# A change to a kernel

A Trainium2 kernel in raw Bass. Each change is traced through the code before it is run; then its result is given, and at the end why.

## The inputs

From the reference program:

~~~python
kernel_name = 'mk_decoder_preln_d1_seqx_r4_7ee32b'
~~~

The reference program's inputs, by name, type and shape:

~~~text
x: float32 [8, 512, 256]
ctx_1024: float32 [8, 512, 256]
L0_attn_Wq: float32 [16, 256, 16]
L0_attn_bq: float32 [16, 16]
L0_attn_Wk: float32 [16, 256, 16]
L0_attn_bk: float32 [16, 16]
L0_attn_Wv: float32 [16, 256, 16]
L0_attn_bv: float32 [16, 16]
L0_attn_Wo: float32 [256, 256]
L0_attn_bo: float32 [256]
L0_xattn_Wq: float32 [256, 256]
L0_xattn_bq: float32 [256]
L0_xattn_Wk: float32 [256, 256]
L0_xattn_bk: float32 [256]
L0_xattn_Wv: float32 [256, 256]
L0_xattn_bv: float32 [256]
L0_ffn_ln1_scale: float32 [256]
L0_ffn_ln1_shift: float32 [256]
L0_ffn_wq: float32 [256, 256]
L0_ffn_wk: float32 [256, 256]
L0_ffn_wv: float32 [256, 256]
L0_ffn_wo: float32 [256, 256]
L0_ffn_bo: float32 [256]
L0_ffn_ln2_scale: float32 [256]
L0_ffn_ln2_shift: float32 [256]
L0_ffn_gate_w: float32 [256, 8]
L0_ffn_w1: float32 [8, 256, 512]
L0_ffn_w2: float32 [8, 256, 512]
L0_ffn_w3: float32 [8, 512, 256]
~~~

## The kernel

This version passes the check below. Parts that the changes do not touch are left out, as marked.

~~~python
import math
from collections import Counter
from contextlib import ExitStack
import concourse.bass as bass
from concourse import mybir
ALU = mybir.AluOpType
ACT = mybir.ActivationFunctionType
AX_X = mybir.AxisListType.X
F32 = mybir.dt.float32
F32R = mybir.dt.float32r
BF16 = mybir.dt.bfloat16
I32 = mybir.dt.int32
U32 = mybir.dt.uint32
P = 128
NSEQ = 8
SEQ = 512
D = 256
KC = D // P
TT = SEQ // P
NT = NSEQ * TT
H = 16
DK = D // H
HG = 4
# ... lines 24 to 30 stand in the diff
MT = (2 * NSEQ * SEQ + E_N * (P - 1)) // P
REGION = NT * P + P
PAD_TILE = E_N * REGION
# ... lines 34 to 37 left out
class Memory:
    def __init__(self, nc, start, end):
        self.nc, self.start, self.at, self.end = nc, start, start, end
    def take(self, name, shape, dt=F32):
        at = self.at
        self.at += -(-math.prod(shape[1:]) * BYTES[dt] // 32) * 32
        assert self.at <= self.end, (name, self.at - self.end)
        return self.nc.alloc_sbuf_tensor_at(name, shape, dt, offset=at)
    def part(self, size):
        self.at += size
        assert self.at <= self.end
# ... lines 49 to 51 left out
def wait(eng, sem, value):
    if not (isinstance(value, int) and value <= 0):
        eng.wait_ge(sem, value)
def wait_apart(eng, sem, value, passed):
    eng.wait_ge(sem, value)
    eng.sem_inc(passed, 1)
SPLIT = ((0, 0), (0, 1), (1, 0))
PRO, FIRST, MID, LAST, DRAIN, TAIL = -1, 0, 1, NSEQ - 1, NSEQ, NSEQ + 1
def kind_of(c):
    return {-1: PRO, 0: FIRST, NSEQ - 1: LAST, NSEQ: DRAIN, NSEQ + 1: TAIL}.get(c, MID)
def each_body(eng, emit, last=NSEQ):
    for c in range(-1, last + 1):
        emit(c, kind_of(c), c % 2)
def runs(kind, off):
    at = {PRO: -1, FIRST: 0, MID: 2, LAST: NSEQ - 1, DRAIN: NSEQ, TAIL: NSEQ + 1}[kind] + off
    return 0 <= at < NSEQ
class Turns:
    def __init__(self, hooks, last=NSEQ):
        self.turn, taken = {}, Counter()
        for c in range(-1, last + 1):
            for at in sorted(hooks):
                for name, off, bank in hooks[at]:
                    if bank is not None and 0 <= c + off < NSEQ:
                        self.turn[c, name] = taken[bank]
                        taken[bank] += 1
    def before(self, c, name):
# ... lines 78 to 96 stand in the diff
    (0, 4): [("mt3", -1, 1)],
    (0, 6): [("stats0", 1, None)],
    (0, 8): [("norm1", 1, None)],
# ... lines 100 to 157 left out
FFN_HOOKS = {at: ROUTE_HOOKS.get(at, []) + ATT_HOOKS.get(at, []) for at in sorted({*ATT_HOOKS, *ROUTE_HOOKS})}
FFN_LAST = NSEQ + 1
# ... lines 160 to 163 left out
LAG_ACT, LAG_SPLIT, LAG_STORE = 0, 1, 4
def attention_phase(nc, mem, rest, consts, x_sb, k_rows, values, name, w, x_dram=None, y_sb=None, out_dram=None, route=None):
    first = x_dram is not None
# ... lines 167 to 173 stand in the diff
            return mem.take(f"{name}_{n}", shape, dt)
        def sb(n, shape, dt=F32):
            return rest.take(f"{name}_{n}", shape, dt)
# ... lines 177 to 180 left out
        def pair(n, shape):
            return [early(f"{n}_{part}", shape, F32R) for part in ("hi", "lo")]
        w_parts = [pair(n, [P, KC, D]) for n in ("wq", "wk", "wv")]
# ... lines 184 to 187 left out
            ln_scale, ln_shift = sb("ln_scale", [P, KC]), sb("ln_shift", [P, KC])
        stats, mv = sb("stats", [P, TT, 6]), sb("mv", [P, TT, 2])
        var_eps, rstd = sb("var_eps", [P, TT]), sb("rstd", [P, TT])
# ... lines 191 to 197 stand in the diff
        rest_both = sb("rest32", [P, 2, SEQ])
        rest32 = [rest_both[:, i, :] for i in range(2)]
        maxes = [sb(f"maxes{i}", [P, HG, TT]) for i in range(2)]
        max_parts = sb("max_parts", [P, P], BF16)
        max_rows = sb("max_rows", [2 * HG * TT, P], BF16)
        ctx_raw = sb("ctx_raw", [P, SEQ])
        bv_wide = ctx_raw[:, 0:KC * P].rearrange("p (c n) -> p c n", c=KC)
        sums = sb("sums", [P, TT, HG])
        w_loaded = [probs[0][:, n * KC * D:(n + 1) * KC * D].rearrange("p (c n) -> p c n", c=KC) for n in range(3)]
        ctx_t = hn[:].rearrange("p t d -> p (t d)").rearrange("p (c n) -> p c n", c=KC)
        row_ps = [ctx.enter_context(nc.psum_tensor(f"{name}_row{i}", [P, SEQ], F32)) for i in range(ROW_BANKS)]
        key_ps = [ctx.enter_context(nc.psum_tensor(f"{name}_key{i}", [P, SEQ], F32)) for i in range(2)]
        ctx_ps = ctx.enter_context(nc.psum_tensor(f"{name}_ctx", [P, SEQ], F32))
        misc_ps = [ctx.enter_context(nc.psum_tensor(f"{name}_misc{i}", [P, SEQ], F32)) for i in range(2)]
        weights_in, consts_in = sem("weights_in"), sem("consts_in")
        x_in = [sem(f"x_in{i}") for i in range(2)] if first else None
        setup_done, ones_done = sem("setup_done"), sem("ones_done")
# ... lines 215 to 217 left out
        parts_out = [[sem(f"parts_out{i}{half}") for half in range(2)] for i in range(2)]
        rows_in = [sem(f"rows_in{g}") for g in range(NG)]
        row_scores, row_max = sem("row_scores"), sem("row_max")
        max_steps, max_out = sem("max_steps"), [sem(f"max_out{i}") for i in range(2)]
        max_in = [sem(f"max_in{g}") for g in range(NG)]
        key_scores, exp_done, mask_done = sem("key_scores"), sem("exp_done"), sem("mask_done")
        pv_done, ctx_out, sums_done = sem("pv_done"), sem("ctx_out"), sem("sums_done")
# ... lines 225 to 230 stand in the diff
        bias_copied = None if first else sem("bias_copied")
        fold_steps = sem("fold_steps")
        BIAS_FULL, BIAS_DONE, FOLD_FULL = (0, 1, 2) if first else (1, 2, 3)
        stream_done, stream_out = (None, None) if first else (sem("stream_done"), sem("stream_out"))
        if not first:
# ... lines 236 to 258 left out
            def write_pads(eng, experts):
                eng.wait_ge(pads_made, 2)
                eng.wait_ge(pads_done, 1)
                for e in experts:
                    at = eng.value_load(pad_at[0:1, e:e + 1], min_val=0, max_val=PAD_TILE - P)
                    eng.dma_start(sorted_dram[bass.ds(at, P), :], pad_row).then_inc(pads_out, 16)
        def slots(c, kind):
            for g in range(NG):
                row = (c, g) if runs(kind, 0) else None
# ... lines 268 to 277 left out
        def late_hooks(c, kind, g, at, lag, flush=True):
# ... lines 279 to 289 left out
        with nc.Block() as block:
            @block.sync
            def _(sp):
                def load_x(c, parity):
                    sp.dma_start(x_sb[:, tiles(c), :],
                                 x_dram[bass.ds(c, 1), :, :].rearrange("o (t p) d -> p (o t) d", p=P)).then_inc(x_in[parity], 16)
                def load_column(dst, src):
                    sp.dma_start(dst, src, allow_slow_non_contiguous=True).then_inc(consts_in, 16)
                if first:
                    load_x(0, 0)
                    load_head_weights(sp, 2)
                    for n, src in enumerate((w["bq"], w["bk"], w["bv"])):
# ... lines 302 to 305 left out
                        load_column(dst[:], src.rearrange("(c p) -> p c", p=P))
                    sp.dma_start(gate[:], w["gate_w"].rearrange("(c p) n -> p c n", p=P)).then_inc(consts_in, 16)
                sp.dma_start(wo[:], w["wo"].rearrange("(c p) n -> p c n", p=P)).then_inc(consts_in, 16)
# ... lines 309 to 324 stand in the diff
                            wait(sp, x_in[b % 2], b // 2 * 16)
                            load_x(b, b % 2)
                    for g, row, key, pv in slots(c, kind):
                        for step in range(NU):
                            for job, b, bank, turn in hooks(c, kind, g, step):
                                if job == "out":
                                    sp.wait_ge(stream_done, (b + 1) * 2)
                                    sp.dma_start(out_dram[b * SEQ:(b + 1) * SEQ, :].rearrange("(t p) d -> p t d", p=P),
# ... lines 333 to 336 left out
                                elif job[:2] == "mt":
                                    mg = int(job[2])
# ... lines 339 to 346 stand in the diff
                        if g < 2 and runs(kind, 0):
                            load_rows(c, g + 2, parity)
                        if g >= 2 and runs(kind, 1):
                            load_rows(c + 1, g - 2, 1 - parity)
                        for job, b, bank, turn in late_hooks(c, kind, g, NU, LAG_STORE, flush=False):
                            if job in PARTS:
                                store_parts(b, PARTS.index(job), 1 - parity)
                each_body(sp, body, last)
                if not first:
                    sp.wait_ge(pads_made, 2)
                    sp.dma_start(sorted_dram[PAD_TILE:PAD_TILE + P, :], pad_row).then_inc(pads_out, 16)
                    sp.dma_start(out_dram[NT * P:(NT + 1) * P, :], pad_row[:, 0:D]).then_inc(pads_out, 16)
# ... lines 359 to 390 stand in the diff
                        wait(pe, ctx_out, c * NG + g)
                    pe.wait_ge(mask_done, (c * NG + g) * TT + (kt + 1))
                    p = probs[g % 2][:, PT_OFF[kt]:PT_OFF[kt + 1]].rearrange("p (h n) -> p h n", h=HG)
                    for h in range(HG):
                        mm = pe.matmul(ctx_ps[VCOLS * h:VCOLS * (h + 1), kt * P:SEQ], values[parity][:, kt, g * HG + h, :],
                                       p[:, h, :], start=(kt == 0), stop=(kt == TT - 1), skip_group_check=True)
                    if kt == TT - 1:
                        mm.then_inc(pv_done, 1)
                def transposes(out, pieces, sem_):
                    for k, piece in enumerate(pieces):
                        mm = pe.transpose(out[:, k * P:(k + 1) * P], piece, ident[:])
                    mm.then_inc(sem_, 1)
                def split_product(out, lhs, rhs, sem_=None):
                    for kc in range(KC):
                        for a, b in SPLIT:
                            mm = pe.matmul(out, lhs(kc, a), rhs(kc, b), start=(kc == 0 and a == b), stop=(kc == KC - 1 and a == 1),
                                           skip_group_check=True)
                    if sem_ is not None:
                        mm.then_inc(sem_, 1)
                def product(out, lhs, rhs, sem_=None):
                    for kc in range(KC):
                        mm = pe.matmul(out, lhs(kc), rhs(kc), start=(kc == 0), stop=(kc == KC - 1), skip_group_check=True)
# ... lines 413 to 420 stand in the diff
                            product(ctx_ps[:, 0:D], lambda kc: bv_wide[:, kc, :], lambda kc: wo[:, kc, :], fold_steps)
# ... lines 422 to 429 stand in the diff
                                pv(*pvg, PV_AT[step], parity if g == 3 else 1 - parity)
                            for job, b, bank, turn in hooks(c, kind, g, step):
# ... lines 432 to 434 left out
                                wait(pe, misc_free[bank], turn)
# ... lines 436 to 439 left out
                                elif job == "gt0":
                                    pe.wait_ge(misc_free[1], turns.before(c, "rt1") + 1)
                                    for t in range(TT):
                                        for kc in range(KC):
                                            mm = pe.matmul(out[:, t * E_N:(t + 1) * E_N], route_ht(kc)[:, t * P:(t + 1) * P], gate[:, kc, :],
                                                           start=(kc == 0), stop=(kc == KC - 1), skip_group_check=True)
                                    mm.then_inc(full, 1)
                                elif job == "cn0":
# ... lines 448 to 451 left out
                                    for t in range(TT):
                                        for at in range(t + 1, TT + 1):
                                            mm = pe.matmul(out[:, at * E_N:(at + 1) * E_N], ones_bf[:], chosen[:, t, :], start=False,
                                                           stop=(t == TT - 1), skip_group_check=True)
                                    mm.then_inc(full, 1)
                                elif job[:2] == "ut":
                                    pe.wait_ge(ctx_out, b * NG + (k + 1))
                                    transposes(out, [ctx_raw[:, t * P:(t + 1) * P] for t in range(TT)], full)
                                elif job[:2] == "mt":
                                    pe.wait_ge(max_steps, (b * NG + (k + 1)) * 2)
                                    pe.transpose(out[:].bitcast(BF16)[:, 0:P], max_parts[:], ident_bf[:]).then_inc(full, 1)
# ... lines 463 to 485 left out
                if not first:
                    pe.wait_ge(weights_in, W_ALL)
                    pe.wait_ge(consts_in, C_ALL)
                    for n in range(3):
                        for k in range(KC):
                            for kc in range(KC):
                                mm = pe.matmul(ctx_ps[:, n * KC + k:n * KC + k + 1], w_loaded[n][:, kc, k * P:(k + 1) * P],
# ... lines 493 to 496 left out
            def _(act):
# ... lines 498 to 513 left out
                def exp_unit(c, g, u):
                    kt, heads = KEY_UNITS[u]
                    n = SEQ - kt * P
                    if u == 0:
                        wait(act, pv_done, c * NG + (g - 1))
                    act.wait_ge(key_scores, (c * NG + g) * NU + (u + 1))
                    at = PT_OFF[kt] + heads[0] * n
                    act.activation(probs[g % 2][:, at:at + len(heads) * n], key_ps[(u + g) % 2][:, 0:len(heads) * n],
                                   ACT.Exp, scale=DK ** -0.5).then_inc(exp_done, 1)
                def body(c, kind, parity):
                    for g, row, key, pvg in slots(c, kind):
                        for step in range(NU):
                            if key:
                                exp_unit(*key, step)
                            for job, b, bank, turn in late_hooks(c, kind, g, step, LAG_ACT):
                                if job in ("nm0", "nm1"):
                                    act.wait_ge(root_done, (b + 1) * 2)
                                    for t in (0, 1) if job == "nm0" else (2, 3):
                                        row = rows_of(b)[:, t, 0:D]
# ... lines 533 to 542 left out
                                if job[:2] == "rt":
                                    act.wait_ge(low_done, min(c + 1, NSEQ) * 4)
                                    act.activation(route_ht(k)[:], src[:], ACT.Identity, scale=ln2_scale[:, k:k + 1],
                                                   bias=ln2_shift[:, k:k + 1]).then_inc(free, 1)
                                elif job[:2] == "mt":
                                    act.activation(max_rows[:], src[:].bitcast(BF16)[0:2 * HG * TT, 0:P], ACT.Copy).then_inc(free, 1)
                                elif job[:2] == "ht":
                                    act.activation(ht[0][:, k, :], src[:], ACT.Copy).then_inc(ht_high, 1)
                                elif job[0] == "v":
                                    act.activation(values[1 - parity][:, 2 * k:2 * k + 2, :, 0:DK],
# ... lines 553 to 555 left out
                                else:
# ... lines 557 to 559 left out
                                    act.activation(parts[j][:, 0, :], src[:], ACT.Identity, bias=bias[:, j % 2, k:k + 1]).then_inc(part_high, 1)
                        if pvg:
                            pc, pg = pvg
                            act.wait_ge(pv_done, pc * NG + (pg + 1))
# ... lines 564 to 566 left out
                def load_expert(e):
                    act.dma_start(route["hidden"][:, e].bitcast(F32), split_dram[e]).then_inc(expert_in, 16)
                def load_experts(c, g):
# ... lines 570 to 576 stand in the diff
                        act.wait_ge(key_scores, NSEQ * NG * NU)
                        load_expert(2)
                        load_expert(6)
                    if (c, g) == (NSEQ, 2):
                        act.wait_ge(pv_done, NSEQ * NG)
                        for e in (3, 4, 7):
                            load_expert(e)
                    if (c, g) == (NSEQ, 3):
# ... lines 585 to 590 left out
            def _(dve):
# ... lines 592 to 607 left out
                def ln_stats_end(b, n):
                    base = b * LN_ALL + n * 4
                    wait_apart(dve, ln_steps, base + 1, passed["dve"])
# ... lines 611 to 620 left out
                def split(b, bank, turn, j):
                    dve.wait_ge(part_high, b * 4 + (j + 1))
                    wait(dve, low_done, b * 4 + (j - 1))
                    dve.scalar_tensor_tensor(out=rest32[j % 2][:], in0=misc_ps[bank][:], scalar=bias[:, j % 2, j // 2:j // 2 + 1],
                                             in1=parts[j][:, 0, :], op0=ALU.add, op1=ALU.subtract).then_inc(misc_free[bank], 1)
                def max_to_parts(b, g):
# ... lines 627 to 633 stand in the diff
                def off_two(c, b):
                    return b == c - 2
                def route_job(c, b, job):
# ... lines 637 to 639 left out
                    def after_apart(step):
                        wait_apart(dve, route_steps, reached(b, step), passed["dve"])
# ... lines 642 to 648 left out
                    elif job == "rs2":
# ... lines 650 to 654 left out
                        wait(dve, rows_normed, b * 2)
# ... lines 656 to 661 left out
                    elif job == "top":
                        wait_apart(dve, misc_free[0], turns.before(c, "gt0") + 1, passed["dve"])
# ... lines 664 to 720 left out
                def make_table():
# ... lines 722 to 735 left out
                    dve.wait_ge(route_steps, reached(NSEQ - 1, "row_of"))
# ... lines 737 to 762 left out
                def body(c, kind, parity):
                    for g, row, key, pvg in slots(c, kind):
                        if kind == PRO and g == 1:
# ... lines 766 to 778 left out
                                dve.wait_ge(bias_copied, 1)
                            dve.tensor_copy(bv_wide, bias[:, 2, :].unsqueeze(2).to_broadcast([P, KC, P])).then_inc(fold_steps, 1)
                        if kind == PRO and g == 3:
# ... lines 782 to 794 stand in the diff
                                elif job[:2] == "ht":
                                    k = int(job[2])
                                    dve.wait_ge(ht_high, b * 2 + (k + 1))
                                    dve.tensor_tensor(ht[1][:, k, :], misc_ps[bank][:], ht[0][:, k, :], ALU.subtract).then_inc(misc_free[bank], 1)
                            for job, b, bank, turn in hooks(c, kind, g, step):
# ... lines 800 to 804 left out
                                elif job == "stats0":
                                    if first:
                                        wait_apart(dve, x_in[0], 16, passed["dve"])
                                    ln_stats(b, 0, xt)
                                elif job == "stats1":
                                    if first:
                                        wait_apart(dve, x_in[b % 2], (b // 2 + 1) * 16, passed["dve"])
# ... lines 812 to 821 left out
                                elif job[:2] == "ut":
# ... lines 823 to 825 left out
                                    dve.reciprocal(sums[:], src[:, :, :, DK]).then_inc(sums_done, 1)
                                    dve.wait_ge(sums_done, b * NG + (k + 1))
                                    dve.tensor_tensor(
                                        ctx_tok[:, :, k * HG * DK:(k + 1) * HG * DK].rearrange("p t (h n) -> p t h n", h=HG),
                                        src[:, :, :, 0:DK], sums[:].unsqueeze(3).to_broadcast([P, TT, HG, DK]),
# ... lines 831 to 844 left out
                each_body(dve, body, last)
                if not first:
# ... lines 847 to 856 stand in the diff
                    pool.wait_ge(made, 2)
                    pool.affine_select(out=before_bf[:], in_=before_bf[:], compare_op=ALU.is_ge, fill=0.0, base=-1,
# ... lines 859 to 863 left out
                def route_job(c, b, job):
                    if job == "root":
                        wait_apart(pool, route_steps, reached(b, "var"), passed["pool"])
                        pool.tensor_tensor(rroot[:], rvar[:], minus_half[:].to_broadcast([P, TT]), ALU.pow).then_inc(root_done, 1)
                        pool.wait_ge(root_done, b * 2 + 1)
                        pool.tensor_tensor(rneg[:], rneg[:], rroot[:], ALU.mult).then_inc(root_done, 1)
                    elif job[:3] == "put":
                        n = int(job[3])
                        if n == 0:
                            pool.wait_ge(rows_normed, (b + 1) * 2)
                            pool.wait_ge(made, MADE_ALL)
                            wait_apart(pool, route_steps, reached(b, "row_of"), passed["pool"])
# ... lines 876 to 878 left out
                def make_pads():
                    pool.wait_ge(misc_free[0], turns.before(NSEQ, "ut3") + 1)
# ... lines 881 to 883 left out
                def body(c, kind, parity):
                    for g, row, key, pvg in slots(c, kind):
                        if (c, g) == (NSEQ + 1, 1):
                            make_pads()
                        for step in range(NU):
                            if key:
                                kc_, kg = key
                                for kt in range(TT):
                                    if step == KEY_DONE[kt] - 1:
                                        wait_apart(pool, exp_done, (kc_ * NG + kg) * NU + KEY_DONE[kt], passed["pool"])
                                        p = probs[kg % 2][:, PT_OFF[kt]:PT_OFF[kt + 1]].rearrange("p (h n) -> p h n", h=HG)[:, :, 0:P]
                                        pool.affine_select(out=p, in_=p, compare_op=ALU.is_ge, fill=0.0, base=0,
                                                           pattern=[[0, HG], [1, P]], channel_multiplier=-1).then_inc(mask_done, 1)
                            for job, b, bank, turn in hooks(c, kind, g, step):
                                if not first and b == c - 2:
                                    route_job(c, b, job)
                                elif job == "norm1":
                                    pool.wait_ge(ln_steps, b * LN_ALL + 3)
                                    pool.tensor_tensor(rstd[:], var_eps[:], minus_half[:].to_broadcast([P, TT]), ALU.pow).then_inc(rstd_done, 1)
# ... lines 903 to 905 left out
                                elif job == "norm2" and kind != PRO:
# ... lines 907 to 909 left out
                                    pool.tensor_tensor(dst, hn[:], rstd[:].unsqueeze(2).to_broadcast([P, TT, D]), ALU.mult).then_inc(norm_done, 1)
                                elif job == "norm3" and not first:
# ... lines 912 to 916 left out
                                    pool.tensor_tensor(var2[:], var2[:], eps[:].to_broadcast([P, TT]), ALU.add).then_inc(rstd_done, 1)
# ... lines 918 to 940 left out
def make_constants(nc, ctx, mem):
    ident, ident_bf, neg_mask = mem.take("ident", [P, P]), mem.take("ident_bf", [P, P], BF16), mem.take("neg_mask", [P, P], BF16)
    minus_half, eps = mem.take("minus_half", [P, 1]), mem.take("eps", [P, 1])
    filled = ctx.enter_context(nc.semaphore("filled"))
    passed = {e: ctx.enter_context(nc.semaphore(f"passed_{e}")) for e in ("sp", "dve", "pool", "act")}
# ... lines 946 to 959 left out
    neg_mask = neg_mask[:].unsqueeze(1).to_broadcast([P, HG, P])
# ... lines 961 to 977 left out
def cross_phase(nc, mem, rest, consts, x_sb, y_sb, w, ctx_dram, past_sems, w_hidden, split_dram):
    ident, minus_half = consts["ident"], consts["minus_half"]
    with ExitStack() as ctx:
        def sb(n, shape, dt=F32):
            return small.take(f"cross_{n}", shape, dt)
        def early(n, shape, dt=F32):
            return mem.take(f"cross_{n}", shape, dt)
        mem, small = mem.again(), rest.again()
        def psum(n, count):
            return [ctx.enter_context(nc.psum_tensor(f"cross_{n}{i}", [P, SEQ], F32)) for i in range(count)]
        def sem(n):
            return ctx.enter_context(nc.semaphore(f"cross_{n}"))
        def pair(n, shape):
# ... lines 991 to 1002 left out
        values = [pair(f"values{i}", [P, TT, D]) for i in range(2)]
        row_max, minus_max = sb("row_max", [P, 2]), sb("minus_max", [P, 2])
# ... lines 1005 to 1016 left out
        passed = consts["passed"]["dve"]
# ... lines 1018 to 1035 left out
        with nc.Block() as block:
# ... lines 1037 to 1068 left out
            def _(pe):
                pe.wait_ge(weights_in, W_ALL)
                for rows, out in zip(w_rows, (misc_ps[0], misc_ps[1], score_ps[0])):
                    for kc in range(KC):
                        for ec in range(KC):
                            mm = pe.transpose(out[:, (kc * KC + ec) * P:(kc * KC + ec + 1) * P],
# ... lines 1075 to 1265 left out
class Spare:
    def __init__(self, tensor):
        self.flat, self.at = tensor[:].rearrange("p t d -> p (t d)"), 0
    def take(self, a, b):
        self.at += a * b
        assert self.at <= NT * ROW
        return self.flat[:, self.at - a * b:self.at].rearrange("p (a b) -> p a b", a=a)
# ... lines 1273 to 1288 left out
def expert_phase(nc, mem, consts, y_sb, w3, route, sorted_dram, result_dram, out_dram):
# ... lines 1290 to 1293 left out
    with ExitStack() as ctx:
# ... lines 1295 to 1299 left out
        def psum(n, count):
            return [ctx.enter_context(nc.psum_tensor(f"expert_{n}{i}", [P, HID], F32)) for i in range(count)]
        def sem(n):
            return ctx.enter_context(nc.semaphore(f"expert_{n}"))
        meta = [mem.take(f"expert_meta{i}", [P, ROW - D]) for i in range(4)]
        rows, rows_t32, hidden_t = two(1, D), two(KC, P), two(HC, P)
        silu, hidden, result = two(1, HID), two(1, HID), two(1, D)
        rows, silu, hidden, result = ([b[:, 0] for b in bufs] for bufs in (rows, silu, hidden, result))
        rows_t = [sb(f"rows_t_{part}", [P, KC, P], F32R) for part in ("hi", "lo")]
        turn_ps, a_ps, b_ps, ht_ps, out_ps = psum("turn", 1), psum("a", 2), psum("b", 2), psum("ht", 1), psum("out", 2)
        passed, passed_act = consts["passed"]["pool"], consts["passed"]["act"]
        rows_in, meta_in = [sem(f"rows_in{i}") for i in range(2)], [sem(f"meta_in{i}") for i in range(4)]
# ... lines 1312 to 1331 left out
        def parts(j):
# ... lines 1333 to 1337 left out
        with nc.Block() as block:
            @block.sync
            def _(sp):
                def row(j):
# ... lines 1342 to 1369 left out
            def _(pe):
# ... lines 1371 to 1373 left out
                def step(j, k, m):
                    turn, hid, out = parts(j)
                    if out is not None:
                        pe.wait_ge(hidden_done, out + 1)
                        wait(pe, ht_done, out)
                        for hc in range(HC):
                            mm = pe.transpose(ht_ps[0][:, hc * P:(hc + 1) * P], hidden[k][:, hc * P:(hc + 1) * P], ident[:])
                        mm.then_inc(ht_full, 1)
                    if turn is not None:
                        pe.wait_ge(rows_in[k], (turn - k) * 8 + 16)
                        wait(pe, rows_t_done, turn)
                        for kc in range(KC):
                            mm = pe.transpose(turn_ps[0][:, kc * P:(kc + 1) * P], rows[k][:, kc * P:(kc + 1) * P], ident[:])
                        mm.then_inc(turned, 1)
                    if hid is not None:
# ... lines 1389 to 1391 left out
                        for n, (ps, full) in enumerate(((a_ps, a_done), (b_ps, b_done))):
                            for kc in range(KC):
                                for x, y in SPLIT:
                                    mm = pe.matmul(ps[h][:], rows_t[x][h][:, kc, :], hidden_w[:, e, y, n, kc, :], start=(kc == 0 and x == y),
                                                   stop=(kc == KC - 1 and x == 1))
                            mm.then_inc(full, 1)
                    if out is not None:
                        e = expert(out)
                        pe.wait_ge(ht_done, out + 1)
                        for hc in range(HC):
                            mm = pe.matmul(out_ps[k][:, 0:D], hidden_t[k][:, hc, :], w3[:, e, hc, :], start=(hc == 0), stop=(hc == HC - 1))
                        mm.then_inc(out_full, 1)
# ... lines 1404 to 1425 left out
            def _(dve):
                def step(j, k, m):
# ... lines 1428 to 1436 left out
                    if out is not None:
                        dve.wait_ge(out_full, out + 1)
                        wait(dve, stored[k], (out - k) * 8)
# ... lines 1440 to 1443 left out
def decoder_layer(nc, a, out_dram):
    with ExitStack() as ctx:
        sbuf = Memory(nc, SBUF_START, SBUF_END)
        x_sb, y_sb = sbuf.take("x_sb", [P, NT, D]), sbuf.take("y_sb", [P, NT, ROW])
        consts = make_constants(nc, ctx, sbuf)
        route = make_route(nc, ctx, sbuf)
        early = sbuf.part(96 * 1024)
        late = sbuf.part(32 * 1024)
        rest = Memory(nc, sbuf.at, SBUF_END)
        route["hidden"] = nc.alloc_sbuf_tensor_at("hidden_w", [P, E_N, 2, 2, KC, HID], F32R, offset=early.start)
        sorted_dram = nc.dram_tensor("sorted_rows", (PAD_TILE + P, ROW), F32).ap()
# ... lines 1455 to 1461 stand in the diff
        cross_phase(nc, early, rest, consts, x_sb, y_sb, {n: a["L0_xattn_" + m] for n, m in dict(
            wq="Wq", wk="Wk", wv="Wv", bq="bq", bk="bk", bv="bv").items()}, a["ctx_1024"], past_sems, (a["L0_ffn_w1"], a["L0_ffn_w2"]), split_dram)
        attention_phase(nc, early, rest, consts, x_sb, k_rows, values, "ffn", {n: a["L0_ffn_" + m] for n, m in dict(
# ... lines 1465 to 1486 left out
~~~

## The check

Each version is built for the chip and then run in the instruction-level simulator with its race detector on. The run must end, and the outputs must be finite and agree with the reference within bounds. A version can fail by a data race, a semaphore race, a deadlock, NaN or inf, wrong values, a read of memory that it has not written, or a refusal by the build. The simulator fills memory that was never written with NaN and refuses most reads of bytes that still belong to an earlier tile. The race detector takes semaphore waits and drains, with what follows from them, as order. Queue order serves between TensorE's matmuls and transposes, except in the row-tile case below; on another engine it does not order a compute instruction's write after an earlier compute instruction's read, whatever the distance. It also counts as data races, when nothing orders them, two engines on one PSUM bank and 32-partition quadrant, reads included; two matmuls from different row tiles of one tiling mode into one bank and quadrant; and two Pool instructions in which different Q7 cores both read or both write the same 16 partitions, the cores being counted from each operand's start partition. A wait on an engine's compute instruction covers its earlier compute instructions. Most reads of SBUF or PSUM bytes last written under another tensor's name are refused, padding included.

## Change 1, to the kernel above

~~~diff
--- before.py
+++ after.py
@@ -24,7 +24,6 @@
 NG = H // HG
 EPS = 1e-5
 MASKED = -1e30
-PAIR_OF_ONES = 1.0019378662109375
 E_N = 8
 HID = 512
 HC = HID // P
@@ -78,19 +77,28 @@
         return self.turn[c, name]
 QROWS = (0, 0, 0, 1, 1, 2)
 KROWS = (0, 1, 2, 0, 1, 0)
-SROWS = len(QROWS) * DK
-MROWS = SROWS + 2
-ROW_UNITS = [(0, (0, 1, 2, 3)), (1, (0, 1)), (1, (2, 3))] + [(2, (h,)) for h in range(HG)] + [(3, (h,)) for h in range(HG)]
+NPROD = len(QROWS)
+LOWER, UPPER = 0, 1
+HEADS_OF = (slice(0, 2), slice(2, 4))
+HEAD_ROWS = {LOWER: slice(0, 98), UPPER: slice(0, 128)}
+MAX_SCORE_ROWS = {LOWER: slice(0, 64), UPPER: slice(64, 128)}
+SHIFT_ROWS = {LOWER: slice(96, 98), UPPER: slice(32, 34)}
+ZERO_ROWS = slice(32, 64)
+PIECE_ROWS = {
+    "q": ((LOWER, 0, 3, 0, 0), (LOWER, 48, 2, 1, 0), (LOWER, 80, 1, 2, 0), (UPPER, 64, 3, 0, 0), (UPPER, 112, 1, 1, 0), (UPPER, 0, 2, 1, 1)),
+    "k": ((LOWER, 0, 3, 0, 1), (LOWER, 48, 2, 0, 1), (LOWER, 80, 1, 0, 0), (UPPER, 64, 3, 0, 1), (UPPER, 112, 1, 0, 0), (UPPER, 0, 1, 1, 0), (UPPER, 16, 1, 0, 0)),
+}
+ROWS_IN = 16 * sum(len(v) for v in PIECE_ROWS.values())
+ROW_UNITS = [(0, ((0, 1), (2, 3))), (1, ((0, 1), (2, 3))), (2, ((0,), (2,))), (2, ((1,), (3,))), (3, ((0,), (2,))), (3, ((1,), (3,)))]
+ROW_AT = {0: 0, 2: 1, 4: 2, 6: 3, 8: 4, 10: 5}
+ROW_FILLS = 2 * len(ROW_UNITS)
 KEY_UNITS = [(0, (h,)) for h in range(HG)] + [(1, (h,)) for h in range(HG)] + [(2, (0, 1)), (2, (2, 3)), (3, (0, 1, 2, 3))]
-NU = len(ROW_UNITS)
-assert NU == len(KEY_UNITS)
+NU = len(KEY_UNITS)
 KEY_DONE = [max(u for u, (kt, _) in enumerate(KEY_UNITS) if kt == t) + 1 for t in range(TT)]
 ROW_BANKS = 3
 PT_OFF = [HG * sum(SEQ - P * j for j in range(t)) for t in range(TT + 1)]
 PV_AT = {1: 0, 4: 1, 7: 2, 9: 3}
 VCOLS = 32
-def row_before(u, g4):
-    return g4 * NU + (u - ROW_BANKS + 1 if u >= ROW_BANKS else {0: 9, 1: 10, 2: 8}[u] + 1 - NU)
 ATT_HOOKS = {
     (0, 2): [("mx3", -1, None)],
     (0, 3): [("ut0", -1, 0)],
@@ -167,7 +175,7 @@
     table, turns, last = (ATT_HOOKS, ATT_TURNS, NSEQ) if first else (FFN_HOOKS, FFN_TURNS, FFN_LAST)
     mem, rest = mem.again(), rest.again()
     ident, ident_bf, neg_mask, minus_half, eps = (consts[n] for n in ("ident", "ident_bf", "neg_mask", "minus_half", "eps"))
-    part_dram = nc.dram_tensor(f"{name}_parts", (2, 4, 3, P, SEQ), BF16).ap()
+    part_dram = nc.dram_tensor(f"{name}_parts", (2, 4, 3, DK, P // DK, SEQ), BF16).ap()
     max_dram = nc.dram_tensor(f"{name}_max", (NG, 2, HG * TT, P), BF16).ap()
     with ExitStack() as ctx:
         def early(n, shape, dt=F32):
@@ -191,7 +199,7 @@
         rstd2, var2 = (None, None) if first else (sb("rstd2", [P, TT]), sb("var2", [P, TT]))
         ht = pair("ht", [P, KC, SEQ])
         parts = [early(f"parts_{n}", [P, 3, SEQ], BF16) for n in PARTS]
-        q_rows = [early(f"q_rows{g}", [MROWS, HG, SEQ], BF16) for g in range(NG)]
+        q_rows = [early(f"q_rows{g}", [P, HG, SEQ], BF16) for g in range(NG)]
         probs = [early(f"probs{i}", [P, PT_OFF[TT]]) for i in range(2)]
         hn = early("hn", [P, TT, D])
         ctx_tok = early("ctx_tok", [P, TT, D])
@@ -225,6 +233,7 @@
         LN_ALL, POWS = (4, 1) if first else (4, 5)
         W_ALL, C_ALL = (16 * 6, 16 * 5) if first else (16 * 3, 16 * 7)
         MEMSETS = 2 if first else 1
+        ONES_ALL = 3 if first else 1
         passed = consts["passed"]
         misc_full, misc_free = [sem(f"misc_full{i}") for i in range(2)], [sem(f"misc_free{i}") for i in range(2)]
         w_high, ht_high = sem("w_high"), sem("ht_high")
@@ -309,16 +318,19 @@
                 sp.dma_start(bo_row[:], w["bo"].rearrange("(o n) -> o n", o=1).to_broadcast([P, D])).then_inc(consts_in, 16)
                 def store_parts(c, j, parity):
                     sp.wait_ge(low_done, c * 4 + (j + 1))
-                    sp.dma_start(part_dram[parity, j].rearrange("s p t -> p s t"), parts[j][:]).then_inc(parts_out[parity][j // 2], 16)
+                    for part in range(3):
+                        sp.dma_start(part_dram[parity, j, part].rearrange("d h t -> h d t"), parts[j][:, part, :]).then_inc(parts_out[parity][j // 2], 16)
                 def load_rows(c, g, parity):
-                    wait_apart(sp, parts_out[parity][g // 2], (c - parity) * 16 + 32, passed["sp"])
+                    wait_apart(sp, parts_out[parity][g // 2], (c - parity) * 48 + 96, passed["sp"])
                     wait(sp, key_scores, ((c - 1) * NG + (g + 1)) * NU)
-                    for rows, order, j0 in ((q_rows, QROWS, 0), (k_rows, KROWS, 1)):
+                    for rows, which, j0 in ((q_rows, "q", 0), (k_rows, "k", 1)):
                         src = part_dram[parity, j0 + g // 2 * 2]
-                        for r, part in enumerate(order):
-                            sp.dma_start(rows[g][r * DK:(r + 1) * DK, :, :],
-                                         src[part, (g % 2) * 64:(g % 2) * 64 + 64, :].rearrange("(h d) t -> d h t", h=HG)
-                                         ).then_inc(rows_in[g], 16)
+                        for half, row, n, part, step in PIECE_ROWS[which]:
+                            at = g % 2 * HG + HEADS_OF[half].start
+                            pieces = src[part:part + (n if step else 1), :, at:at + 2, :].rearrange("s d h t -> s d (h t)")
+                            if not step:
+                                pieces = pieces.to_broadcast([n, DK, 2 * SEQ])
+                            sp.dma_start(rows[g][row:row + n * DK, HEADS_OF[half], :].rearrange("r h t -> r (h t)"), pieces).then_inc(rows_in[g], 16)
                 def body(c, kind, parity):
                     if first and kind in (PRO, FIRST):
                         for b in range(2, 4) if kind == PRO else range(4, NSEQ):
@@ -339,8 +351,9 @@
                                     sp.wait_ge(misc_free[1], turn + 1)
                                     sp.dma_start(max_dram[mg].rearrange("s r t -> (s r) t"), max_rows[:]).then_inc(max_out[mg % 2], 16)
                                     sp.wait_ge(max_out[mg % 2], (b * 2 + (mg // 2 + 1)) * 16)
-                                    sp.dma_start(q_rows[mg][SROWS:MROWS, :, :].rearrange("s h t -> s (h t)"),
-                                                 max_dram[mg].rearrange("s r t -> s (r t)")).then_inc(max_in[mg], 16)
+                                    for half in (LOWER, UPPER):
+                                        sp.dma_start(q_rows[mg][SHIFT_ROWS[half], HEADS_OF[half], :].rearrange("s h t -> s (h t)"),
+                                                     max_dram[mg][:, half * 2 * TT:(half + 1) * 2 * TT, :].rearrange("s r p -> s (r p)")).then_inc(max_in[mg], 16)
                             for job, b, bank, turn in late_hooks(c, kind, g, step, LAG_STORE, flush=False):
                                 if job in PARTS:
                                     store_parts(b, PARTS.index(job), 1 - parity)
@@ -359,32 +372,37 @@
                     write_pads(sp, range(0, E_N // 2))
                     sp.wait_ge(pads_out, (2 + E_N) * 16)
                 for mg in range(NG):
-                    sp.wait_ge(max_in[mg], 16 * NSEQ)
+                    sp.wait_ge(max_in[mg], 32 * NSEQ)
             @block.tensor
             def _(pe):
                 def rows_unit(c, g, u):
-                    qt, heads = ROW_UNITS[u]
+                    qt, pair = ROW_UNITS[u]
                     n = (qt + 1) * P
-                    out = row_ps[u % ROW_BANKS]
+                    fill = (c * NG + g) * ROW_FILLS + 2 * u
+                    outs = [row_ps[(fill + half) % ROW_BANKS] for half in (LOWER, UPPER)]
                     if u == 0:
-                        pe.wait_ge(rows_in[g], (c + 1) * (16 * 2 * len(QROWS)))
-                    wait(pe, row_max, row_before(u, c * NG + g))
-                    for k, h in enumerate(heads):
-                        pe.matmul(out[:, k * n:(k + 1) * n], q_rows[g][0:SROWS, h, qt * P:(qt + 1) * P],
-                                  k_rows[g][0:SROWS, h, 0:n], start=(k == 0), stop=False, skip_group_check=True)
-                    diag = out[:, 0:len(heads) * n].rearrange("p (h n) -> p h n", n=n)[:, :, qt * P:n]
-                    pe.matmul(diag, ident_bf[:], neg_mask[:, 0:len(heads), :], start=False, stop=True,
-                              skip_group_check=True).then_inc(row_scores, 1)
+                        pe.wait_ge(rows_in[g], (c + 1) * ROWS_IN)
+                    wait(pe, row_max, fill + 2 - ROW_BANKS)
+                    for k in range(len(pair[LOWER])):
+                        for half in (LOWER, UPPER):
+                            rows, h = MAX_SCORE_ROWS[half], pair[half][k]
+                            pe.matmul(outs[half][:, k * n:(k + 1) * n], q_rows[g][rows, h, qt * P:(qt + 1) * P],
+                                      k_rows[g][rows, h, 0:n], start=(k == 0), stop=False, skip_group_check=True)
+                    for half in (LOWER, UPPER):
+                        heads = len(pair[half])
+                        diag = outs[half][:, 0:heads * n].rearrange("p (h n) -> p h n", n=n)[:, :, qt * P:n]
+                        pe.matmul(diag, ident_bf[:], neg_mask[:, 0:heads, :], start=False, stop=True,
+                                  skip_group_check=True).then_inc(row_scores, 1)
                 def key_unit(c, g, u):
                     kt, heads = KEY_UNITS[u]
                     n = SEQ - kt * P
                     out = key_ps[(u + g) % 2]
                     if u == 0:
-                        pe.wait_ge(max_in[g], (c + 1) * 16)
+                        pe.wait_ge(max_in[g], (c + 1) * 32)
                     wait(pe, exp_done, (c * NG + g) * NU + (u - 1))
                     for k, h in enumerate(heads):
-                        mm = pe.matmul(out[:, k * n:(k + 1) * n], k_rows[g][0:MROWS, h, kt * P:(kt + 1) * P],
-                                       q_rows[g][0:MROWS, h, kt * P:SEQ], start=True, stop=True, skip_group_check=True)
+                        mm = pe.matmul(out[:, k * n:(k + 1) * n], k_rows[g][HEAD_ROWS[h // 2], h, kt * P:(kt + 1) * P],
+                                       q_rows[g][HEAD_ROWS[h // 2], h, kt * P:SEQ], start=True, stop=True, skip_group_check=True)
                     mm.then_inc(key_scores, 1)
                 def pv(c, g, kt, parity):
                     if kt == 0:
@@ -413,8 +431,8 @@
                     if sem_ is not None:
                         mm.then_inc(sem_, 1)
                 def body(c, kind, parity):
-                    if kind == FIRST and first:
-                        pe.wait_ge(ones_done, NG)
+                    if kind == FIRST:
+                        pe.wait_ge(ones_done, ONES_ALL)
                     for g, row, key, pvg in slots(c, kind):
                         if kind == PRO and g == 3:
                             pe.wait_ge(fold_steps, BIAS_DONE)
@@ -422,8 +440,8 @@
                         if kind == FIRST and g == 3:
                             pe.wait_ge(setup_done, MEMSETS + 3 + 1)
                         for step in range(NU):
-                            if row:
-                                rows_unit(*row, step)
+                            if row and step in ROW_AT:
+                                rows_unit(*row, ROW_AT[step])
                             if key:
                                 key_unit(*key, step)
                             if pvg and step in PV_AT:
@@ -570,7 +588,7 @@
                     if (c, g) == (NSEQ - 1, 2):
                         act.wait_ge(misc_full[1], turns.before(c - 1, "v1") + 1)
                         for rows in rows_in:
-                            act.wait_ge(rows, NSEQ * (16 * 2 * len(QROWS)))
+                            act.wait_ge(rows, NSEQ * ROWS_IN)
                         load_expert(0)
                         load_expert(1)
                     if (c, g) == (NSEQ, 1):
@@ -627,7 +645,7 @@
                     g4 = b * NG + g
                     mflat = maxes[g % 2][:].rearrange("p h t -> p (h t)")
                     m = HG * TT
-                    dve.wait_ge(row_max, (g4 + 1) * NU)
+                    dve.wait_ge(row_max, (g4 + 1) * ROW_FILLS)
                     dve.tensor_copy(max_parts[:, 0:m], mflat).then_inc(max_steps, 1)
                     dve.wait_ge(max_steps, g4 * 2 + 1)
                     dve.tensor_tensor(max_parts[:, m:2 * m], mflat, max_parts[:, 0:m], ALU.subtract).then_inc(max_steps, 1)
@@ -782,13 +800,16 @@
                             dve.wait_ge(fold_steps, FOLD_FULL)
                             dve.tensor_tensor(bo_row[:], ctx_ps[:, 0:D], bo_row[:], ALU.add).then_inc(setup_done, 1)
                         for step in range(NU):
-                            if row:
-                                qt, heads = ROW_UNITS[step]
+                            if row and step in ROW_AT:
+                                qt, pair = ROW_UNITS[ROW_AT[step]]
                                 n = (qt + 1) * P
-                                dve.wait_ge(row_scores, (c * NG + g) * NU + (step + 1))
-                                dve.tensor_reduce(maxes[g % 2][:, heads[0]:heads[-1] + 1, qt],
-                                                  row_ps[step % ROW_BANKS][:, 0:len(heads) * n].rearrange("p (h n) -> p h n", n=n),
-                                                  AX_X, ALU.max, negate=True).then_inc(row_max, 1)
+                                for half in (LOWER, UPPER):
+                                    fill = (c * NG + g) * ROW_FILLS + 2 * ROW_AT[step] + half
+                                    heads = pair[half]
+                                    dve.wait_ge(row_scores, fill + 1)
+                                    dve.tensor_reduce(maxes[g % 2][:, heads[0]:heads[-1] + 1, qt],
+                                                      row_ps[fill % ROW_BANKS][:, 0:len(heads) * n].rearrange("p (h n) -> p h n", n=n),
+                                                      AX_X, ALU.max, negate=True).then_inc(row_max, 1)
                             for job, b, bank, turn in late_hooks(c, kind, g, step, LAG_SPLIT):
                                 if job in PARTS:
                                     split(b, bank, turn, PARTS.index(job))
@@ -847,10 +868,16 @@
                     make_table()
             @block.gpsimd
             def _(pool):
+                for rows in q_rows + (k_rows if first else []):
+                    ins = pool.memset(rows[ZERO_ROWS, HEADS_OF[UPPER], :], 0.0)
+                ins.then_inc(ones_done, 1)
+                pool.wait_ge(ones_done, 1)
                 if first:
-                    for n, rows in enumerate(k_rows):
-                        pool.memset(rows[SROWS:MROWS, :, :].bitcast(F32), PAIR_OF_ONES).then_inc(ones_done, 1)
-                        pool.wait_ge(ones_done, n + 1)
+                    for half in (LOWER, UPPER):
+                        for rows in k_rows:
+                            ins = pool.memset(rows[SHIFT_ROWS[half], HEADS_OF[half], :], 1.0)
+                        ins.then_inc(ones_done, 1)
+                        pool.wait_ge(ones_done, 2 + half)
                 else:
                     pool.iota(iota_i[:], pattern=[[1, E_N]], base=0, channel_multiplier=0).then_inc(made, 1)
                     pool.memset(before_bf[:], 1.0).then_inc(made, 1)
@@ -1455,7 +1482,7 @@
         split_dram = nc.dram_tensor("split_weights", (E_N, P, 2, 2, KC, HID), F32).ap()
         result_dram = nc.dram_tensor("result_rows", ((NT + 1) * P, D), F32).ap()
         route["sorted_dram"], route["split_dram"] = sorted_dram, split_dram
-        k_rows = [late.take(f"k_rows{g}", [MROWS, HG, SEQ], BF16) for g in range(NG)]
+        k_rows = [late.take(f"k_rows{g}", [P, HG, SEQ], BF16) for g in range(NG)]
         values = [late.take(f"values{i}", [P, TT, H, VCOLS]) for i in range(2)]
         past_sems = attention_phase(nc, early, rest, consts, x_sb, k_rows, values, "self", {n: a["L0_attn_" + m] for n, m in dict(
             wq="Wq", wk="Wk", wv="Wv", wo="Wo", bq="bq", bk="bk", bv="bv", bo="bo").items()}, x_dram=a["x"])
~~~

### Trace

1. The hunks, in the diff's order.
- Constants: `PAIR_OF_ONES` goes. A two-half row layout, `ROWS_IN`, `ROW_AT` and `ROW_FILLS` come in, with six row units instead of eleven. `row_before` goes.
- `part_dram` becomes (2,4,3,16,8,512). `q_rows` and `k_rows` take 128 partitions.
- `ONES_ALL` is 3 or 1.
- SP: three stores per part, 13 row loads per group, two max loads per group; `parts_out`, `rows_in` and `max_in` counts change.
- PE: 64-row score matmuls into two of three `row_ps` banks, with two `row_scores` increments per unit. Key units use 98 or 128 rows. The `ones_done` wait runs in both phases.
- Act: the expert loads wait on the new `rows_in` total. DVE: twelve reduces per group. Pool: zero and one memsets.

2. Is every product still present once? Lower q holds part 0 three times at 0..47, part 1 twice at 48..79 and part 2 at 80..95. Lower k holds 0,1,2 / 0,1 / 0. The pairs are (0,0),(0,1),(0,2),(1,0),(1,1),(2,0), as in `QROWS`/`KROWS`. Upper rows 64..111 give part 0 against 0,1,2, and rows 112..127 give (1,0). Rows 0..31 of q step over parts 1,2 against k parts 1,0, giving (1,1),(2,0). The sum agrees.

3. Rows that nothing loads: lower key matmuls read 0:98, where 96:98 is the shift. Upper ones read 0:128: 0..31 and 64..127 are loaded, 32..33 are the shift, and 34..63 must be zero. `pool.memset(rows[ZERO_ROWS, HEADS_OF[UPPER], :], 0.0)` writes them for q in each phase and for k in the first. In "ffn" the `k_rows` tensors are the same objects and no DMA names rows 32..63 of the upper heads, so the zeros and ones remain. Rows 98..127 of the lower heads are never read.

4. Pool order: the zero memset starts at partition 32, so core 0 writes 32..47. The later `[32:34]` memset also has core 0 there. Its earlier overlapping write is covered by `pool.wait_ge(ones_done, 1)`. The lower ones at 96:98 end with count 2 and the upper ones with 3; Pool waits for both before any full-partition instruction, whose cores would differ. In "ffn" it waits for 1 before `iota`. The four memsets within each group use the same cores and different tensors. PE waits for 3 or 1 before row units, which exist only from c=0.

5. Could the max DMA into q rows 32:34 race the zero memset? It follows `max_out`, the copy to `max_rows`, the max transpose, the reduces and the row matmuls, all behind PE's `ones_done` wait. The row DMAs touch other partitions or other head columns. For expert 2 over `q_rows`, the Act wait on all `key_scores` carries the memset with it.

6. Stores: `part_dram[parity, j, part].rearrange("d h t -> h d t")` walks h, d, t, and the source partition is h*16+d. The order matches element by element, and the SBUF side steps partitions only in dim 0. Loads: `"s d h t -> s d (h t)"` merges, since h steps 512. For n=3 the source is [3,16,1024] and the destination [48,1024]: 49152 elements each, same order. The ranks differ, [8,16,512] against [128,512] for the stores too. Does the builder accept that? The Trainium skill does not state a shape rule for DMA operands, so this stays a residual risk. Repeated source elements are broadcasts, which the skill's DMA page permits; destinations name each element once.

7. Counts on `parts_out`: two j values by three stores by 16 give 96 per round. c=0 waits for 96, c=2 for 2*48+96=192, c=7 (parity 1) for 6*48+96=384, the fourth round's total. Each needs every increment. The load count is 6+7=13, so `ROWS_IN` is 208; c=7 waits for 1664 and Act waits for the same. `max_in` gets 32 per batch and ends at 256, as SP waits.
The Act lines before `parts[j][:, 0, :]` is overwritten are left out. If one waits on `parts_out` with the old counts, the overwrite could meet a store still reading. That cannot be decided here.

8. Max rows: r is h*4+t, high parts first. `max_dram[mg][:, half*8:(half+1)*8, :]` selects heads 0,1 or 2,3, and (r p) has 1024 elements, matching `[2, 1024]`. k holds bf16 1.0 there. The maximum now omits (1,1) and (2,0), which only moves the softmax shift slightly; the key scores keep all six products, and the shift cancels in normalisation.

9. Row banks: g4=0, unit 0 has fill 0, with banks 0 and 1 and no effective wait. Unit 1 has fill 2, banks 2 and 0, and waits `row_max` 1, so fill 0 is reduced. Unit 2 has fill 4, banks 1 and 2, and waits 3: fills 1 and 2 are done. Unit 5, fill 10, uses banks 1 and 2 and waits 9, after fills 7 and 8. The next group starts at fill 12 and waits 11, so fill 10 is done and banks 0 and 1 are free of fills 9 and 10. The last, g4=31, ends at 384 = 32*12, which is the `max_to_parts` count. DVE uses the same `fill % ROW_BANKS`.

10. Row tiles: the lower matmul uses rows 0:64 and the upper 64:128, always in different banks. The two tiles meet in one bank only across units, and the `row_max` wait orders that through the earlier diagonal matmul. Do the diagonal matmuls cross row tiles? `ident_bf[:]` has 128 rows and so covers the whole array, a different mode from the 64-row pair; the stated race concerns different tiles of one mode. Queue order then applies. The start flag on k=0 clears the bits, k=1 overwrites its own columns, and the mask adds. Widths are 256, 512 and 384 at most, within one bank. Key units with K=98 and 128 both start at row 0, in one tiling mode.

11. Progress: PE at step s needs the lower reduce of step s-2, or of step 10 at a slot boundary. DVE reaches that reduce after work from earlier steps, whose PE producers are already issued. All four heads of each qt get a maximum before `mx`. Sizes per partition do not change, since only partitions grow.

12. Weighing: no printed line gives a certain fault. The riskiest access is the pair of row-tiled score matmuls in rotating banks, closed by `wait(pe, row_max, fill + 2 - ROW_BANKS)`. Residual risks are a data race from an unseen `parts_out` wait and a refusal of unequal DMA ranks. The forecast is a pass.

Verdict before the run: it passes the check (chance of passing: 69 in 100).

### Result

The version passed the check. It also gave the right result on a Trainium2 chip.

## Why change 1 passed

A near version failed with a data race:

~~~text
RaceCondition: Serialization hazard (Pool instruction with Q7 core 0 writing SBUF partitions 32-47 then Pool instruction with Q7 core 2 writing SBUF partitions 32-47): the earlier instruction is Pool instruction #29 and engine Pool is only synchronized with Pool instructions through #21 when the current instruction issues; two Q7 cores both reading, or both writing, the same 16 SBUF partitions at the same time can corrupt data and hang the Pool engine (seen on trn2 hardware). Make the Pool engine wait for the earlier instruction's completion before it issues the current one.
Earlier instruction:
[cut]
~~~

From that version to this one:

~~~diff
--- before.py
+++ after.py
@@ -234,5 +234,5 @@
         W_ALL, C_ALL = (16 * 6, 16 * 5) if first else (16 * 3, 16 * 7)
         MEMSETS = 2 if first else 1
-        ONES_ALL = 2 if first else 1
+        ONES_ALL = 3 if first else 1
         passed = consts["passed"]
         misc_full, misc_free = [sem(f"misc_full{i}") for i in range(2)], [sem(f"misc_free{i}") for i in range(2)]
@@ -872,10 +872,11 @@
                     ins = pool.memset(rows[ZERO_ROWS, HEADS_OF[UPPER], :], 0.0)
                 ins.then_inc(ones_done, 1)
+                pool.wait_ge(ones_done, 1)
                 if first:
-                    pool.wait_ge(ones_done, 1)
-                    for rows in k_rows:
-                        for half in (LOWER, UPPER):
+                    for half in (LOWER, UPPER):
+                        for rows in k_rows:
                             ins = pool.memset(rows[SHIFT_ROWS[half], HEADS_OF[half], :], 1.0)
-                    ins.then_inc(ones_done, 1)
+                        ins.then_inc(ones_done, 1)
+                        pool.wait_ge(ones_done, 2 + half)
                 else:
                     pool.iota(iota_i[:], pattern=[[1, E_N]], base=0, channel_multiplier=0).then_inc(made, 1)
~~~

The fragile place is Pool's start-up. `pool.memset(rows[ZERO_ROWS, HEADS_OF[UPPER], :], 0.0)` and the upper `SHIFT_ROWS` memset start at partition 32, so core 0 writes 32-47. A Pool operand starting at partition 0 gives those partitions to core 2. The message states the rule: Pool must wait for the earlier instruction's completion before another core writes them. It names partitions, not a tensor.

The near version waited after the zero memsets only, inside `if first:`, and never after the shift memsets. The numbers fit "self": 29 - 21 = 8, the eight shift memsets over four `k_rows` and two halves, the last one upper. #21 is then likely the last zero memset and #29 the last shift memset. The cut message does not name the later instruction; a full-partition write such as `rstd` in `norm1` is likely.

In this version `pool.wait_ge(ones_done, 2 + half)` follows each half's memsets and closes that pair. The `pool.wait_ge(ones_done, 1)` moved out of `if first:` also separates the "ffn" zero memsets from `pool.iota`; that gap in the near version was not run separately. `ONES_ALL = 3 if first else 1` matches the increments, so PE's row units start only after every memset.

The trace in hindsight. The forecast was right. Step 4 decided it: it counted cores from partition 32, and placed the waits for 2 and 3 before any full-partition Pool instruction. Step 12 nevertheless ranked the row-tiled matmuls as riskiest, not this place.

Step 4 is false in "The four memsets within each group": the zero group in "self" has eight, four `q_rows` and four `k_rows`. The other recounted numbers hold.

Step 7 rested on left-out Act lines, and step 6 left the unequal DMA ranks open. The pass settles that the build accepts those ranks, and that the checker finds no race over `parts_out`.

To carry over. When Pool memsets starting at a nonzero partition are added, count the Q7 cores from each operand's start and check that Pool has a wait for the last such memset, or an explicit drain, before its next instruction in which another core writes those partitions, in every branch and even for a different tensor.
